# A change to a kernel

A Trainium2 kernel in raw Bass. Each change is traced through the code before it is run; then its result is given, and at the end why.

## The inputs

From the reference program:

~~~python
kernel_name = 'mk_vit_tower_d2_tok_img768_r4_ec25e6'
~~~

The reference program's inputs, by name, type and shape:

~~~text
x: float32 [16, 3, 96, 96]
L0_tok_ln1_g: float32 [768]
L0_tok_ln1_b: float32 [768]
L0_tok_W: float32 [768, 192]
L0_tok_b: float32 [192]
L0_tok_ln2_g: float32 [192]
L0_tok_ln2_b: float32 [192]
L0_tok_cls_token: float32 [192]
L0_tok_pos_embed: float32 [1, 37, 192]
L0_attn_log_slope: float32 [12]
L0_attn_Wq: float32 [192, 192]
L0_attn_Wk: float32 [192, 192]
L0_attn_Wv: float32 [192, 192]
L0_attn_Wo: float32 [192, 192]
L0_attn_Wg1: float32 [192, 16]
L0_attn_Wg2: float32 [16, 192]
L0_attn_ln_w: float32 [192]
L0_attn_ln_b: float32 [192]
L0_ffn_norm1_w: float32 [192]
L0_ffn_w_qkv: float32 [192, 1152]
L0_ffn_w_out: float32 [768, 192]
L0_ffn_norm2_w: float32 [192]
L0_ffn_w_router: float32 [192, 16]
L0_ffn_w_gate_up: float32 [16, 192, 768]
L0_ffn_w_down: float32 [16, 384, 192]
L1_attn_w_qkv: float32 [576, 192]
L1_attn_g_qkv: float32 [192]
L1_attn_w_proj: float32 [192, 192]
L1_attn_g_proj: float32 [192]
L1_ffn_gate_weight: float32 [8, 192]
L1_ffn_gate_bias: float32 [8]
L1_ffn_w1: float32 [8, 128, 192]
L1_ffn_w2: float32 [8, 192, 128]
L1_ffn_w3: float32 [8, 128, 192]
L1_ffn_sw1: float32 [128, 192]
L1_ffn_sw2: float32 [192, 128]
L1_ffn_sw3: float32 [128, 192]
~~~

## The kernel

This version passes the check below. Parts that the changes do not touch are left out, as marked.

~~~python
from contextlib import ExitStack
import numpy as np
import concourse.bass as bass
from concourse import mybir
ALU = mybir.AluOpType
ACT = mybir.ActivationFunctionType
AX = mybir.AxisListType
F32 = mybir.dt.float32
BF16 = mybir.dt.bfloat16
U32 = mybir.dt.uint32
IMAGES = 16
PATCHES = 36
SEQ = PATCHES + 1
PER_TILE = 3
ROWS = PER_TILE * SEQ
TILES = -(-IMAGES // PER_TILE)
GROUP = 3
GROUPS = TILES // GROUP
COLS = GROUP * ROWS
TOKENS = IMAGES * SEQ
E = 192
KH = E // 2
PD = 768
PCH = PD // 128
HEADS = 12
HD1 = E // HEADS
HD2 = 64
KV = 3
REP = HEADS // KV
EXPERTS0, FF0 = 16, 384
EXPERTS1, FF1 = 8, 128
MASKED = -1e30
MAGIC = 1.5 * 2.0 ** 23
RING = 4
BLOCK = 128
ASSIGNED = 2 * TOKENS
BLOCKS = (ASSIGNED + EXPERTS0 * (BLOCK - 1)) // BLOCK
OVERFLOW = BLOCKS - EXPERTS0
MORE = -(-TOKENS // BLOCK) - 1
SLOTS = BLOCKS * BLOCK
STAGES = {"first": range(EXPERTS0 + 3), "late": range(EXPERTS0 + 3, BLOCKS)}
CONST_PARTS = (("ident", 128), ("swap", 128), ("causal", ROWS), ("block", ROWS), ("ahead", ROWS),
# ... lines 43 to 46 left out
CONST_AT = {}
# ... lines 48 to 51 left out
CONST_WIDTH = _at
LN_PATCH, LN_EMBED, LN_H0, LN_DECAY, LN_H1, RMS_GQA, RMS_MOE, LN_H2, RMS_TERN, RMS_PROJ, LN_H3 = range(11)
NORMS = 11
NORM_ORDER = ([(LN_PATCH, g) for g in range(GROUPS)]
# ... lines 56 to 60 left out
EPS = {n: 1e-6 if n in (RMS_GQA, RMS_MOE) else 1e-5 for n in range(NORMS)}
def live_cols(g):
    return min(COLS, TOKENS - g * COLS)
class Semaphores(dict):
    def __init__(self, nc, ctx):
        super().__init__()
        self.nc, self.ctx = nc, ctx
    def __missing__(self, name):
        self[name] = self.ctx.enter_context(self.nc.semaphore(name))
        return self[name]
def vit_tower(nc, consts, patches, w_patch, ln1_gb, rows_e, pos_rows, cls_rows, slopes, wqk1, wv1, wo1, wg1, wg2,
              norm_cols, wqk2, wv2, wout2, wrouter0, w_gate_up, w_down, w_tern, g_tern, w_gate1, gate_bias,
              w13, w2, out):
    with ExitStack() as ctx:
        S = Semaphores(nc, ctx)
        def sb(name, shape, dt=F32):
            return ctx.enter_context(nc.sbuf_tensor(name, shape, dt))
        c_sb = sb("consts_sb", [128, CONST_WIDTH])
        xs_dram = nc.dram_tensor("xs_dram", (TOKENS, E), F32, kind="Internal").ap()
        ys_dram = nc.dram_tensor("ys_dram", (2 * TOKENS + SLOTS, E), F32, kind="Internal").ap()
# ... lines 81 to 97 left out
        UP_SLOTS, DOWN_SLOTS = 3, 4
        def const(name, rows=128):
            at, width = CONST_AT[name]
            return c_sb[0:rows, at:at + width]
# ... lines 102 to 117 left out
        def part(area, at, rows, pattern, **sizes):
            n = 1
            for size in sizes.values():
                n *= size
            return area[0:rows, at:at + n].rearrange(f"rows ({pattern}) -> rows {pattern}", **sizes)
# ... lines 123 to 143 left out
        PB = 3
        area_e = sb("area_e", [128, 2 * PB * HEADS * ROWS])
        p_buf = part(area_e, 0, ROWS, "s p n", s=PB, p=HEADS, n=ROWS)
# ... lines 147 to 155 left out
        nmax = sb("nmax", [ROWS, TILES, HEADS])
# ... lines 157 to 182 left out
        XB, YB = 4, 3
# ... lines 184 to 196 left out
        q_scale = sb("q_scale", [ROWS, TILES])
# ... lines 198 to 210 left out
        psum = [ctx.enter_context(nc.psum_tensor(f"slot{n}", [128, 2, 512], F32)) for n in range(RING)]
        def by_tile(slot, width=E, rows=ROWS):
            return slot[:].rearrange("p b (s x) -> p (b s) x", s=2)[0:rows, 0:GROUP, 0:width]
        def tile_cols(t):
            return slice(t * ROWS, (t + 1) * ROWS)
        def group_tiles(g):
            return range(g * GROUP, (g + 1) * GROUP)
        def gt(g):
            return slice(g * GROUP, (g + 1) * GROUP)
        def gcols(g, n=COLS):
            return slice(g * COLS, g * COLS + n)
        def on_tiles(ap, n=GROUP):
            return ap.unsqueeze(1).to_broadcast([ap.shape[0], n, ap.shape[1]])
        def along(ap, n):
            return ap.unsqueeze(2).to_broadcast([ap.shape[0], ap.shape[1], n])
        slot_of = {}
        ring = {"uses": 0, "freed": [[] for _ in range(RING)]}
        def take(pe, key, *freed_by):
            n = ring["uses"] % RING
            for s, value in ring["freed"][n]:
                pe.wait_ge(S[s], value)
            ring["freed"][n] = list(freed_by)
            ring["uses"] += 1
            slot_of[key] = psum[n]
            return psum[n]
        def nth(norm, g):
            return NORM_ORDER.index((norm, g)) + 1
        def late_needed(engine):
            used = engine.value_load(used_u[0:1, 0:1], min_val=0, max_val=OVERFLOW)
            return used > len(STAGES["first"]) - EXPERTS0
        block = ctx.enter_context(nc.Block())
        @block.tensor
        def _(pe):
            mm, tr = nc.tensor.matmul, nc.tensor.transpose
            def rows_to_columns(src, g, key, ready, *freed_by):
                slot = take(pe, key, *freed_by)
                for c in range(2):
                    for i, t in enumerate(group_tiles(g)):
                        last = tr(slot[0:KH, c, i * ROWS:(i + 1) * ROWS], src[:, t, c * KH:(c + 1) * KH],
                                  ident[0:ROWS, 0:ROWS])
                last.then_inc(S[ready], 1)
            def project_rows(lhs, w, g, key, ready, *freed_by):
                slot = take(pe, key, *freed_by)
                for i, t in enumerate(group_tiles(g)):
                    for c in range(2):
                        last = mm(by_tile(slot, w.shape[2])[:, i, :], lhs[:, c, tile_cols(t)], w[:, c, :],
                                  start=(c == 0), stop=(c == 1))
                last.then_inc(S[ready], 1)
# ... lines 259 to 303 left out
            def energies(t):
                for jp in range(2):
                    slot = take(pe, ("energy", t, jp), ("energy_decayed", 2 * t + jp + 1))
                    for m in range(3):
                        for b in range(2):
                            r = 32 * (2 * jp + b)
                            last = mm(slot[0:ROWS, b, m * ROWS:(m + 1) * ROWS], qk1[r:r + 32, 1, m, tile_cols(t)],
                                      qk1[r:r + 32, 0, m, tile_cols(t)], start=True, stop=True)
                    last.then_inc(S["energy_done"], 1)
            def decay_values(t):
                slot = take(pe, ("decay_out", t), ("o1_gated", t + 1))
                pe.wait_ge(S["energy_decayed"], 2 * t + 2)
                for m in range(3):
                    for j in range(4):
                        at = t * E + (4 * m + j) * HD1
                        last = mm(slot[32 * j:32 * j + 32, 0, m * ROWS:(m + 1) * ROWS], v1_wide[:, at:at + 32],
                                  p_buf[:, t % PB, j * 3 + m, :], start=True, stop=True)
                last.then_inc(S["decay_out_done"], 1)
            pe.wait_ge(S["v1_silu"], GROUPS)
            pe.wait_ge(S["v1_edge"], 1)
            def project_out1(g):
                pe.wait_ge(S["o1_gated"], 3 * g + 3)
                slot = take(pe, ("attn1", g), ("attn1_normed", g + 1))
                for i, t in enumerate(group_tiles(g)):
                    for m in range(3):
                        last = mm(by_tile(slot)[:, i, :], o1_c[:, m, tile_cols(t)], wo1_sb[:, m, :],
                                  start=(m == 0), stop=(m == 2))
                last.then_inc(S["attn1_done"], 1)
# ... lines 332 to 340 left out
            def project_qk2(g, u):
                n = 4 * g + u
                slot = take(pe, ("qk2", g, u), ("qk2_raw", n + 1))
                for b in range(2):
                    for c in range(2):
                        last = mm(slot[:, b, 0:COLS], wqk2_sb[:, c, 2 * u + b, :], x_t[:, c, gcols(g)],
                                  start=(c == 0), stop=(c == 1))
                last.then_inc(S["qk2_done"], 1)
            def swap_qk2(g, u):
                n = 4 * g + u
                pe.wait_ge(S["qk2_raw"], n + 1)
                slot = take(pe, ("swap", g, u), ("qk2_sin", n + 1))
                for b in range(2):
                    last = mm(slot[:, b, 0:COLS], const("swap"), raw[:, n % 2, b, :], start=True, stop=True)
                last.then_inc(S["qk2_swapped"], 1)
# ... lines 356 to 368 left out
            def masked_scores2(t):
                for u, heads in enumerate((REP, 2)):
                    slot = take(pe, ("score2", t, u), ("probs", 2 * t + u + 1))
                    for b in range(2):
                        mm(slot[0:ROWS, b, 0:heads * ROWS], ident_bf[0:ROWS, 0:ROWS],
                           on_tiles(causal_bf[:], heads), start=True, stop=False, skip_group_check=True)
                    for i in range(heads):
                        for b in range(2):
                            q, k = (i, 6) if u == 0 else (4 + i, 7)
                            r = 64 * b
                            last = mm(slot[0:ROWS, b, i * ROWS:(i + 1) * ROWS], qk2[r:r + 64, q, tile_cols(t)],
                                      qk2[r:r + 64, k, tile_cols(t)], start=False, stop=True, skip_group_check=True)
                    last.then_inc(S["score_done"], 1)
            def turn_probs(base, t):
                for u, heads in enumerate((8, 4)):
                    n = base + t
                    slot = take(pe, ("probs_t", n, u), ("probs_t_dve" if u == 0 else "probs_t_act", n + 1))
                    if base == 0:
                        pe.wait_ge(S["probs_scaled"], 2 * n + u + 1)
                    else:
                        pe.wait_ge(S["probs"], 2 * n + 2)
                    for i in range(heads):
                        last = tr(slot[0:ROWS, i // 4, (i % 4) * ROWS:(i % 4 + 1) * ROWS],
                                  p_buf[:, (TILES + n) % PB, 8 * u + i, :], ident[0:ROWS, 0:ROWS])
                    last.then_inc(S["probs_turned"], 1)
            def attend2(t):
                pe.wait_ge(S["probs_t_dve"], t + 1)
                pe.wait_ge(S["probs_t_act"], t + 1)
                slot = take(pe, ("attend2", t), ("o2_t_ready", t + 1))
                for b, at, heads, kvs in ((0, 0, 4, (0, 1)), (1, 8, 2, (2, 2))):
                    for half, kv in enumerate(kvs):
                        first = at + half * heads
                        last = mm(slot[64 * half:64 * half + 64, b, 0:heads * ROWS], v2[:, t, kv, :],
                                  pt_buf[:, t % PB, first:first + heads, :], start=True, stop=True)
                last.then_inc(S["attended"], 1)
            def project_out2(g):
                pe.wait_ge(S["o2_t_ready"], 3 * g + 3)
                slot = take(pe, ("attn2", g), ("hh_ready", g + 1))
                for i, t in enumerate(group_tiles(g)):
                    for c in range(6):
                        last = mm(by_tile(slot)[:, i, :], o2_t[:, c, tile_cols(t)], wout2_sb[:, c, :],
                                  start=(c == 0), stop=(c == 5))
                last.then_inc(S["attn2_done"], 1)
# ... lines 412 to 429 left out
            def feed_up(n, w, columns):
                for part in range(2):
                    slot = take(pe, ("ff", n, part), ("ff_silu" if part == 0 else "ff_hidden", n + 1))
                    for c in range(2):
                        for g in range(GROUPS):
                            last = mm(slot[:, g, 0:live_cols(g)], w(c, part), columns[:, c, gcols(g, live_cols(g))],
                                      start=(c == 0), stop=(c == 1))
                    last.then_inc(S["ff_up"], 1)
            def feed_down(n, down, pieces, hidden_after):
                for g in range(GROUPS):
                    slot = take(pe, ("down", n, g), ("ff_added", GROUPS * n + g + 1))
                    pe.wait_ge(S["ff_hidden"], hidden_after)
                    for i, t in enumerate(group_tiles(g)):
                        rows = min(ROWS, TOKENS - t * ROWS)
                        for c in range(pieces):
                            last = mm(by_tile(slot, rows=rows)[:, i, :], hid[:, n % 2, c, t * ROWS:t * ROWS + rows],
                                      down[:, c, :], start=(c == 0), stop=(c == pieces - 1))
                    last.then_inc(S["ff_down"], 1)
# ... lines 448 to 469 left out
                def turn_block(n):
                    pe.wait_ge(S[f"{when}_in{n % XB}"], 16 * (n // XB + 1))
                    slot = take(pe, (when, "turned", n), (f"{when}_columns", n + 1))
                    for c in range(2):
                        last = tr(slot[0:KH, 0, c * BLOCK:(c + 1) * BLOCK], xb[:, n % XB, c * KH:(c + 1) * KH], ident)
                    last.then_inc(S[f"{when}_turned"], 1)
                def block_up(n):
                    pe.wait_ge(S[f"{when}_columns"], n + 1)
                    pe.wait_ge(S[f"{when}_up_loaded{n % UP_SLOTS}"], 16 * (n // UP_SLOTS + 1))
                    slot = take(pe, (when, "up", n), (f"{when}_hidden", n + 1))
                    for gate_or_up in range(2):
                        for m in range(FF0 // 128):
                            at = gate_or_up * FF0 + m * 128
                            for c in range(2):
                                last = mm(slot[:, gate_or_up, m * BLOCK:(m + 1) * BLOCK],
                                          wgu_sb[:, n % UP_SLOTS, c, at:at + 128], xb_t[:, n % 2, c, :],
                                          start=(c == 0), stop=(c == 1))
                        last.then_inc(S[f"{when}_up"], 1)
                def block_down(n):
                    pe.wait_ge(S[f"{when}_hidden"], n + 1)
                    pe.wait_ge(S[f"{when}_down_loaded{n % DOWN_SLOTS}"], 16 * (n // DOWN_SLOTS + 1))
                    slot = take(pe, (when, "down", n), (f"{when}_out", n + 1))
                    for c in range(3):
                        last = mm(slot[:, 0, 0:E], hid_t[:, n % 2, c, :], wdn_sb[:, n % DOWN_SLOTS, c, :],
                                  start=(c == 0), stop=(c == 2))
                    last.then_inc(S[f"{when}_down"], 1)
# ... lines 496 to 502 left out
                        block_down(n - 1)
                pe.wait_ge(S[f"{when}_out"], len(blocks))
                ring["freed"] = [[] for _ in range(RING)]
            pe.wait_ge(S["slots_ready"], 1)
            late = late_needed(pe)
            run_blocks("first")
            with pe.If(late):
                run_blocks("late")
            def turn_ints(g, n):
                pe.wait_ge(S["quantised"], n + 1)
                slot = take(pe, ("ints_t", n), ("ints_t_ready", n + 1))
                view = slot[:].bitcast(BF16)
                for c in range(2):
                    for i, t in enumerate(group_tiles(g)):
                        last = tr(view[0:KH, c, i * 112:i * 112 + ROWS], q_int[:, t, c * KH:(c + 1) * KH],
                                  ident_bf[0:ROWS, 0:ROWS])
                last.then_inc(S["ints_turned"], 1)
            def project_ints(g):
                turn_ints(g, g)
                slot = take(pe, ("dq", g), ("dq_ready", g + 1))
                for i, t in enumerate(group_tiles(g)):
                    pe.wait_ge(S["diag_ready"], t + 1)
                    last = mm(slot[:, 0, i * ROWS:(i + 1) * ROWS], ones[0:ROWS, :], diag[:, t % 2, :],
                              start=True, stop=True)
                    last.then_inc(S["dq_done"], 1)
                pe.wait_ge(S["tern_ready"], 1)
                pe.wait_ge(S["ints_t_ready"], g + 1)
                for m in range(3):
                    slot = take(pe, ("qk3", g, m), ("k3_scaled", 3 * g + m + 1), ("q3_copied", 3 * g + m + 1))
                    for b in range(2):
                        for c in range(2):
                            at = b * 384 + m * 128
                            last = mm(slot[:, b, 0:COLS], tern[:, c, at:at + 128], q_int_t[:, c, gcols(g)],
                                      start=(c == 0), stop=(c == 1))
                    last.then_inc(S["qk3_done"], 1)
                project_rows(q_int_t, tern[:, :, 768:960], g, ("v3", g), "v3_done", ("v3_scaled", g + 1))
            def masked_scores3(t):
                n = TILES + t
                for jp in range(2):
                    slot = take(pe, ("score3", t, jp), ("below_max", 2 * t + jp + 1))
                    for b in range(2):
                        mm(slot[0:ROWS, b, 0:COLS], ident_bf[0:ROWS, 0:ROWS], on_tiles(block_bf[:], 3),
                           start=True, stop=False, skip_group_check=True)
                    for m in range(3):
                        for b in range(2):
                            r = 32 * (2 * jp + b)
                            last = mm(slot[0:ROWS, b, m * ROWS:(m + 1) * ROWS], qk3[r:r + 32, 0, m, tile_cols(t)],
                                      qk3[r:r + 32, 1, m, tile_cols(t)], start=False, stop=True, skip_group_check=True)
                    last.then_inc(S["score_done"], 1)
            def attend3(t):
                n = TILES + t
                pe.wait_ge(S["probs_t_dve"], n + 1)
                pe.wait_ge(S["probs_t_act"], n + 1)
                slot = take(pe, ("attend3", t), ("o3_columns", t + 1))
                for m in range(3):
                    for j in range(4):
                        p = 3 * j + m
                        at = (t * HEADS + 4 * m + j) * (HD1 + 1)
                        last = mm(slot[32 * j:32 * j + 32, 0, m * ROWS:(m + 1) * ROWS], v3_wide[:, at:at + 32],
                                  pt_buf[:, n % PB, p, :], start=True, stop=True)
                last.then_inc(S["attended"], 1)
            def turn_back3(t):
                pe.wait_ge(S["o3_columns"], t + 1)
                slot = take(pe, ("o3_rows", t), ("o3_scaled", t + 1))
                for m in range(3):
                    last = tr(slot[0:ROWS, 0, m * 128:(m + 1) * 128], o3_c[:, t % 2, m * ROWS:(m + 1) * ROWS], ident)
                last.then_inc(S["o3_turned"], 1)
            project_ints(0)
            for t in range(TILES):
                if t == 1:
                    project_ints(1)
                pe.wait_ge(S["k3_scaled"], 3 * (t // GROUP) + 3)
                pe.wait_ge(S["q3_copied"], 3 * (t // GROUP) + 3)
                pe.wait_ge(S["v3_scaled"], t // GROUP + 1)
                masked_scores3(t)
                if t >= 1:
                    turn_probs(TILES, t - 1)
                if t >= 2:
                    attend3(t - 2)
                if t >= 3:
                    turn_back3(t - 3)
            def project_out3(g):
                pe.wait_ge(S["ints_t_ready"], 2 + g + 1)
                project_rows(q_int_t, tern[:, :, 960:1152], g, ("attn3", g), "attn3_done", ("h3_ready", g + 1))
# ... lines 587 to 598 left out
            def w13(n):
                return lambda c, part: w13_sb[:, c, order[n], part * FF1:(part + 1) * FF1]
            shared = []
            for g in range(GROUPS):
                pe.wait_ge(S["x_normed"], 6 + g + 1)
                rows_to_columns(xn, g, ("x4_t", g), "x_turned", ("x_t_ready", 4 + g + 1))
                if not shared:
                    shared = [take(pe, ("ff", 0, part), ("ff_silu" if part == 0 else "ff_hidden", 1)) for part in range(2)]
                pe.wait_ge(S["x_t_ready"], 4 + g + 1)
                for part in range(2):
# ... lines 609 to 620 left out
        def _(sp):
            def load(dst, src, sem):
                sp.dma_start(dst, src).then_inc(S[sem], 16)
# ... lines 624 to 646 left out
            def expert_of(b):
                return b if b < EXPERTS0 else overflow_expert[b - EXPERTS0]
            def load_up(when, n):
                if n < len(STAGES[when]):
                    if n >= UP_SLOTS:
                        sp.wait_ge(S[f"{when}_up"], 2 * (n - UP_SLOTS + 1))
                    load(wgu_sb[:, n % UP_SLOTS], w_gate_up[expert_of(STAGES[when][n])].rearrange("(c p) n -> p c n", p=KH),
                         f"{when}_up_loaded{n % UP_SLOTS}")
            def load_down(when, n):
                if n < len(STAGES[when]):
                    if n >= DOWN_SLOTS:
                        sp.wait_ge(S[f"{when}_down"], n - DOWN_SLOTS + 1)
                    load(wdn_sb[:, n % DOWN_SLOTS], w_down[expert_of(STAGES[when][n])].rearrange("(c p) n -> p c n", p=128),
                         f"{when}_down_loaded{n % DOWN_SLOTS}")
            def first_weights(when):
                for n in range(UP_SLOTS):
                    load_up(when, n)
                    load_down(when, n)
            def stream_blocks(when):
                for n in range(len(STAGES[when])):
                    load_up(when, n + UP_SLOTS)
                    load_down(when, n + UP_SLOTS)
# ... lines 669 to 705 left out
            def power(norm, g):
                pool.wait_ge(S["norm_var"], nth(norm, g))
                nc.gpsimd.tensor_tensor(rstd[:, norm, gt(g)], ve[:, norm, gt(g)], half_neg[:, gt(g)],
                                        ALU.pow).then_inc(S["norm_rstd"], 1)
# ... lines 710 to 729 left out
            nc.gpsimd.tensor_copy(before_bf[:], const("before"))
# ... lines 731 to 762 left out
                def gather(n):
                    if n < len(blocks):
                        if n >= XB:
                            pool.wait_ge(S[f"{when}_turned"], n - XB + 1)
                        nc.gpsimd.indirect_dma_start(
                            xb[:, n % XB, :], None, xs_dram,
                            bass.IndirectOffsetOnAxis(ap=source_u[:, blocks[n]:blocks[n] + 1], axis=0)).then_inc(
                                S[f"{when}_in{n % XB}"], 16)
# ... lines 771 to 790 left out
        def _(act):
            fn = nc.scalar.activation
            act.wait_ge(S["ln1_loaded"], 16)
            for g in range(GROUPS):
                for u in range(PCH // 2):
                    act.wait_ge(S["patch_turned"], 3 * g + u + 1)
                    for b in ((1,) if g == 0 else (0, 1)):
                        c = 2 * u + b
                        fn(patch_t[:, c, gcols(g)], slot_of[("patch_t", g, u)][:, b, 0:COLS], ACT.Identity,
                           scale=ln1_sb[:, 0, c:c + 1], bias=ln1_sb[:, 1, c:c + 1]).then_inc(S["patch_t_act"], 1)
            act.wait_ge(S["consts_loaded"], 16)
            act.wait_ge(S["slopes_loaded"], 16)
            for hd in range(HEADS):
                last = fn(decay[:, hd % 4, hd // 4, :], const("ahead", ROWS), ACT.Exp, scale=slope_sb[:, hd:hd + 1])
            last.then_inc(S["decay_exp"], 1)
            def columns(key, turned, n, g, dst, ready):
                act.wait_ge(S[turned], n)
                fn(dst[:, :, gcols(g)], slot_of[key][0:KH, :, 0:COLS], ACT.Copy).then_inc(S[ready], 1)
            for g in range(GROUPS):
                columns(("x0_t", g), "x_turned", g + 1, g, x_t, "x_t_ready")
                for m in range(3):
                    act.wait_ge(S["qk1_done"], 3 * g + m + 1)
                    fn(qk1[:, :, m, gcols(g)], slot_of[("qk1", g, m)][:, :, 0:COLS], ACT.Silu).then_inc(S["qk1_silu"], 1)
                act.wait_ge(S["v1_done"], g + 1)
                fn(v1[:, gt(g), :], by_tile(slot_of[("v1", g)]), ACT.Silu).then_inc(S["v1_silu"], 1)
                act.wait_ge(S["g1_done"], g + 1)
                fn(g1_t[:, gcols(g)], slot_of[("g1", g)][0:KH, 0, 0:COLS], ACT.Copy).then_inc(S["g1_copied"], 1)
                for u, parts in enumerate((slice(0, 2), slice(2, 3))):
                    act.wait_ge(S["gate1_done"], 2 * g + u + 1)
                    fn(gate1[:, parts, gcols(g)], slot_of[("gate1", g, u)][:, 0:2 - u, 0:COLS], ACT.Tanh,
                       scale=0.5).then_inc(S["gate1_tanh"], 1)
            act.wait_ge(S["norm_cols_loaded"], 16)
            for g in range(GROUPS):
                act.wait_ge(S["x_turned"], 2 + g + 1)
                for c in range(2):
                    last = fn(x_t[:, c, gcols(g)], slot_of[("x1_t", g)][0:KH, c, 0:COLS], ACT.Copy,
                              scale=ncol_sb[:, c, 0:1])
                last.then_inc(S["x_t_ready"], 1)
                for u in range(4):
                    n = 4 * g + u
                    act.wait_ge(S["qk2_done"], n + 1)
                    if n >= 2:
                        act.wait_ge(S["qk2_swapped"], n - 1)
                        act.wait_ge(S["qk2_cos"], n - 1)
                    fn(raw[:, n % 2], slot_of[("qk2", g, u)][:, :, 0:COLS], ACT.Copy).then_inc(S["qk2_raw"], 1)
                act.wait_ge(S["v2_done"], g + 1)
                src = by_tile(slot_of[("v2", g)])
                for i, t in enumerate(group_tiles(g)):
                    last = fn(v2[:, t, :, :], src[:, i, :].rearrange("p (k d) -> p k d", k=KV), ACT.Copy)
                last.then_inc(S["v2_copied"], 1)
            def exps(n, unit, heads, src):
                act.wait_ge(S["nmax_ready"], 2 * n + unit + 1)
                if n >= PB:
                    act.wait_ge(S["probs_turned"], 2 * (n - PB + 1))
                for i in range(heads):
                    at = 8 * unit + i
                    last = fn(p_buf[:, (TILES + n) % PB, at, :], src(i), ACT.Exp, bias=nmax[:, n, at:at + 1],
                              accum_out=rsum[:, n, at:at + 1])
                last.then_inc(S["probs"], 1)
            def turned_probs(n):
                act.wait_ge(S["probs_turned"], 2 * n + 2)
                if n >= PB:
                    act.wait_ge(S["attended"], n - PB + 1)
                fn(pt_buf[:, n % PB, 8:12, :], slot_of[("probs_t", n, 1)][0:ROWS, 0, 0:4 * ROWS].rearrange(
                    "p (i x) -> p i x", x=ROWS), ACT.Copy).then_inc(S["probs_t_act"], 1)
            def columns2(t):
                act.wait_ge(S["attended"], t + 1)
                for b, c in enumerate((slice(0, 4), slice(4, 6))):
                    heads = 4 - 2 * b
                    last = fn(o2_t[:, c, tile_cols(t)], slot_of[("attend2", t)][:, b, 0:heads * ROWS].rearrange(
                        "p (i n) -> p i n", n=ROWS), ACT.Copy)
                last.then_inc(S["o2_t_ready"], 1)
# ... lines 863 to 873 left out
            for g in range(GROUPS):
                act.wait_ge(S["x_turned"], 4 + g + 1)
                for c in range(2):
                    last = fn(m_t[:, c, gcols(g)], slot_of[("m_t", g)][0:KH, c, 0:COLS], ACT.Copy,
                              scale=ncol_sb[:, c, 1:2])
                last.then_inc(S["m_t_ready"], 1)
            act.wait_ge(S["top0_ready"], 1)
            fn(pair_w[:, 1, :], rt[0][:, :, 0], ACT.Exp).then_inc(S["router_exp"], 1)
            def run_blocks(when):
                blocks = STAGES[when]
                def block_columns(n):
                    act.wait_ge(S[f"{when}_turned"], n + 1)
                    if n >= 2:
                        act.wait_ge(S[f"{when}_up"], 2 * (n - 1))
                    for c in range(2):
                        last = fn(xb_t[:, n % 2, c, :], slot_of[(when, "turned", n)][0:KH, 0, c * BLOCK:(c + 1) * BLOCK],
                                  ACT.Copy, scale=ncol_sb[:, c, 1:2])
                    last.then_inc(S[f"{when}_columns"], 1)
                block_columns(0)
                for n in range(len(blocks)):
                    if n + 1 < len(blocks):
                        block_columns(n + 1)
                    act.wait_ge(S[f"{when}_up"], 2 * n + 1)
                    if n >= 2:
                        act.wait_ge(S[f"{when}_hidden"], n - 1)
                    fn(sb_silu[:, n % 2, :], slot_of[(when, "up", n)][:, 0, 0:3 * BLOCK],
                       ACT.Silu).then_inc(S[f"{when}_silu"], 1)
            act.wait_ge(S["slots_ready"], 1)
            late = late_needed(act)
            run_blocks("first")
            with act.If(late):
                run_blocks("late")
            def silu(n):
                act.wait_ge(S["ff_up"], 2 * n + 1)
                if n >= 2:
                    act.wait_ge(S["ff_hidden"], n - 1)
                for g in range(GROUPS):
                    last = fn(silu_buf[:, n % 2, gcols(g, live_cols(g))], slot_of[("ff", n, 0)][:, g, 0:live_cols(g)],
                              ACT.Silu)
                last.then_inc(S["ff_silu"], 1)
            def int_columns(n, g):
                act.wait_ge(S["ints_turned"], n + 1)
                view = slot_of[("ints_t", n)][:].bitcast(BF16)
                for c in range(2):
                    last = fn(q_int_t[:, c, gcols(g)].rearrange("p (i x) -> p i x", x=ROWS),
                              view[0:KH, c, 0:3 * 112].rearrange("p (i x) -> p i x", x=112)[:, :, 0:ROWS], ACT.Copy)
                last.then_inc(S["ints_t_ready"], 1)
            def scales_and_queries(g):
                int_columns(g, g)
                act.wait_ge(S["dq_done"], 3 * g + 3)
                fn(dq[:, gcols(g)], slot_of[("dq", g)][:, 0, 0:COLS], ACT.Copy).then_inc(S["dq_ready"], 1)
                for m in range(3):
                    act.wait_ge(S["qk3_done"], 3 * g + m + 1)
                    fn(qk3[:, 0, m, gcols(g)], slot_of[("qk3", g, m)][:, 0, 0:COLS], ACT.Copy).then_inc(S["q3_copied"], 1)
            def columns3(t):
                act.wait_ge(S["attended"], TILES + t + 1)
                if t >= 2:
                    act.wait_ge(S["o3_turned"], t - 1)
                fn(o3_c[:, t % 2, :], slot_of[("attend3", t)][:, 0, 0:COLS], ACT.Copy).then_inc(S["o3_columns"], 1)
            for g in range(GROUPS):
                scales_and_queries(g)
            for t in range(TILES):
                n = TILES + t
                for jp in range(2):
                    act.wait_ge(S["below_max"], 2 * t + jp + 1)
                    p = p_buf[:, (TILES + n) % PB, 6 * jp:6 * jp + 6, :]
                    fn(p, p, ACT.Exp, scale=q_scale[:, t:t + 1]).then_inc(S["probs"], 1)
                if t >= 1:
                    turned_probs(TILES + t - 1)
                if t >= 2:
                    columns3(t - 2)
            turned_probs(2 * TILES - 1)
            columns3(TILES - 2)
            columns3(TILES - 1)
            for g in range(GROUPS):
                int_columns(2 + g, g)
            for g in range(GROUPS):
                columns(("x4_t", g), "x_turned", 6 + g + 1, g, x_t, "x_t_ready")
            silu(0)
            for g in range(GROUPS):
                act.wait_ge(S["logits1_done"], g + 1)
                fn(lg[:, gt(g), 0:EXPERTS1], by_tile(slot_of[("logits1", g)], EXPERTS1),
                   ACT.Sigmoid).then_inc(S["logits1_sigmoid"], 1)
            for n in range(1, EXPERTS1 + 1):
                silu(n)
        @block.vector
        def _(dve):
            v = nc.vector
            link = {"n": 0}
            def after(ins):
                link["n"] += 1
                ins.then_inc(S["dve_step"], 1)
                dve.wait_ge(S["dve_step"], link["n"])
            def statistics(norm, g, src, square=False, pieces=1, rms=None, plain=True, begun=0):
                width = src.shape[2] // pieces
                for i, t in enumerate(group_tiles(g)):
                    if i < begun:
                        continue
                    for p in range(pieces):
                        last = v.bn_stats(stats[:, t, p, :], src[:, i, p * width:(p + 1) * width])
                after(last)
                for t in group_tiles(g):
                    last = v.bn_aggr(mv[:, norm, t, :], stats[:, t, 0:pieces, :].rearrange("p a b -> p (a b)"))
                after(last)
                if square:
                    after(v.tensor_tensor(vt[:, norm, gt(g)], mv[:, norm, gt(g), 0], mv[:, norm, gt(g), 0], ALU.mult))
# ... lines 980 to 987 left out
            def normalise(norm, g, dst, src, centre=True, rms=None):
                scale = norm if rms is None else rms
                dve.wait_ge(S["norm_rstd"], nth(scale, g))
                for i, t in enumerate(group_tiles(g)):
                    r = rstd[:, scale, t:t + 1]
                    if centre:
                        last = v.tensor_scalar(dst[:, i, :], src[:, i, :], mv[:, norm, t, 0:1], r, ALU.subtract, ALU.mult)
                    else:
                        last = v.tensor_scalar(dst[:, i, :], src[:, i, :], r, None, ALU.mult)
                return last
# ... lines 998 to 1032 left out
            def gated(t):
                dve.wait_ge(S["decay_out_done"], t + 1)
                dve.wait_ge(S["gate1_tanh"], 2 * (t // GROUP) + 2)
                v.scalar_tensor_tensor(o1_c[:, :, tile_cols(t)], gate1[:, :, tile_cols(t)], 1.0,
                                       slot_of[("decay_out", t)][:, 0, 0:COLS].rearrange("p (m n) -> p m n", m=3),
                                       ALU.add, ALU.mult).then_inc(S["o1_gated"], 1)
            def decayed(t):
                for jp in range(2):
                    dve.wait_ge(S["energy_done"], 2 * t + jp + 1)
                    if t >= PB:
                        dve.wait_ge(S["decay_out_done"], t - PB + 1)
                    v.tensor_tensor(p_buf[:, t % PB, 6 * jp:6 * jp + 6, :].rearrange("p (b m) n -> p b (m n)", b=2),
                                    slot_of[("energy", t, jp)][0:ROWS, :, 0:COLS],
                                    decay[:, 2 * jp:2 * jp + 2].rearrange("p b m n -> p b (m n)"),
                                    ALU.mult).then_inc(S["energy_decayed"], 1)
            def decay_norm_statistics(g):
                dve.wait_ge(S["attn1_done"], g + 1)
                statistics(LN_DECAY, g, by_tile(slot_of[("attn1", g)]))
            def h1_and_statistics(g):
                last = normalise(LN_DECAY, g, z0[:, gt(g), :], by_tile(slot_of[("attn1", g)]))
                last.then_inc(S["attn1_normed"], 1)
                dve.wait_ge(S["attn1_normed"], g + 1)
                after(v.tensor_tensor(z0[:, gt(g), :], z0[:, gt(g), :], on_tiles(re_sb[:, 3, :]), ALU.mult))
                dve.wait_ge(S["h0_shifted"], g + 1)
                v.tensor_tensor(h[1][:, gt(g), :], h[1][:, gt(g), :], z0[:, gt(g), :], ALU.add).then_inc(S["h1_ready"], 1)
                dve.wait_ge(S["h1_ready"], g + 1)
                statistics(LN_H1, g, h[1][:, gt(g), :], rms=RMS_GQA)
            def gqa_rows(g):
                normalise(LN_H1, g, xn[:, gt(g), :], h[1][:, gt(g), :], rms=RMS_GQA).then_inc(S["x_normed"], 1)
            def x2_rows(g):
                normalise(LN_H1, g, x2[:, gt(g), :], h[1][:, gt(g), :]).then_inc(S["x2_ready"], 1)
# ... lines 1064 to 1099 left out
            def negative_max(n, unit, src, per):
                dve.wait_ge(S["score_done"], 2 * n + unit + 1)
                at = (8 if n < TILES else 6) * unit
                dst = nmax[:, n % TILES, at:at + 2 * per].rearrange("p (b i) -> p b i", b=2)
                return v.tensor_reduce(dst, src, AX.X, ALU.max, negate=True)
            def turned_probs(n):
                dve.wait_ge(S["probs_turned"], 2 * n + 1)
                if n >= PB:
                    dve.wait_ge(S["attended"], n - PB + 1)
                v.tensor_copy(pt_buf[:, n % PB, 0:8, :].rearrange("p (b i) x -> p b (i x)", b=2),
                              slot_of[("probs_t", n, 0)][0:ROWS, :, 0:4 * ROWS]).then_inc(S["probs_t_dve"], 1)
            def scaled_probs(t, u):
                dve.wait_ge(S["probs"], 2 * t + u + 1)
                heads = slice(8 * u, 8 + 4 * u)
                after(v.reciprocal(rsum[:, t, heads], rsum[:, t, heads]))
                p = p_buf[:, t % PB, heads, :]
                v.tensor_tensor(p, p, along(rsum[:, t:t + 1, heads].rearrange("p t h -> p (t h)"), ROWS),
                                ALU.mult).then_inc(S["probs_scaled"], 1)
# ... lines 1118 to 1182 left out
            def spread(ap, n):
                return ap.unsqueeze(2).to_broadcast([ROWS, 2 * TILES, n])
# ... lines 1185 to 1247 left out
            def hidden(n, buffer, piece):
                dve.wait_ge(S["ff_silu"], n + 1)
                dve.wait_ge(S["ff_up"], 2 * n + 2)
                for g in range(GROUPS):
                    cols = gcols(g, live_cols(g))
                    last = v.tensor_tensor(hid[:, buffer, piece, cols], silu_buf[:, n % 2, cols],
                                           slot_of[("ff", n, 1)][:, g, 0:live_cols(g)], ALU.mult)
                last.then_inc(S["ff_hidden"], 1)
            def add_expert(n, dst, weight):
                for g in range(GROUPS):
                    dve.wait_ge(S["ff_down"], GROUPS * n + g + 1)
                    for i, t in enumerate(group_tiles(g)):
                        rows = min(ROWS, TOKENS - t * ROWS)
                        last = v.scalar_tensor_tensor(dst[0:rows, t, :], by_tile(slot_of[("down", n, g)], rows=rows)[:, i, :],
                                                      weight(t, rows), dst[0:rows, t, :], ALU.mult, ALU.add)
                    last.then_inc(S["ff_added"], 1)
            def gained(g, norm, src, gain, centre):
                for i, t in enumerate(group_tiles(g)):
                    if centre:
                        last = v.scalar_tensor_tensor(qa[:, t, :], src[:, i, :], mv[:, norm, t, 0:1], gt_sb[:, gain, :],
                                                      ALU.subtract, ALU.mult)
                    else:
                        last = v.tensor_tensor(qa[:, t, :], src[:, i, :], gt_sb[:, gain, :], ALU.mult)
                after(last)
                return v.tensor_reduce(amax[:, gt(g), 0:1], qa[:, gt(g), :], AX.X, ALU.max, apply_absolute_value=True)
            def quantise(g, n, scale):
                k = n // 2
                after(v.tensor_tensor(amax[:, gt(g), 0], amax[:, gt(g), 0], scale, ALU.mult))
                after(v.tensor_scalar(amax[:, gt(g), 1:2], amax[:, gt(g), 0:1], 1e-5, 1.0 / 127.0, ALU.max, ALU.mult))
                after(v.reciprocal(amax[:, gt(g), 2:3], amax[:, gt(g), 1:2]))
                v.tensor_scalar(amax[:, gt(g), 3:4], amax[:, gt(g), 1:2], tern_mean[0:ROWS, k:k + 1], None, ALU.mult)
                after(v.tensor_tensor(amax[:, gt(g), 2], amax[:, gt(g), 2], scale, ALU.mult))
                for t in group_tiles(g):
                    last = v.tensor_scalar(qb[:, t, :], qa[:, t, :], amax[:, t, 2:3], 127.0, ALU.mult, ALU.min)
                after(last)
                after(v.tensor_scalar(qb[:, gt(g), :], qb[:, gt(g), :], -128.0, MAGIC, ALU.max, ALU.add))
                v.tensor_scalar(q_int[:, gt(g), :], qb[:, gt(g), :], MAGIC, None, ALU.subtract).then_inc(S["quantised"], 1)
            def h2_rows(g):
                dve.wait_ge(S[f"tokens_back{g}"], 32 if g == 0 else 64)
                for k in range(2):
                    for t in group_tiles(g):
                        rows = min(ROWS, TOKENS - t * ROWS)
                        last = v.scalar_tensor_tensor(h[2][0:rows, t, :], yg[0:rows, k, t, :], pair_w[0:rows, k, t:t + 1],
                                                      h[2][0:rows, t, :], ALU.mult, ALU.add)
                    after(last)
                statistics(LN_H2, g, h[2][:, gt(g), :], rms=RMS_TERN, plain=False)
                after(gained(g, LN_H2, h[2][:, gt(g), :], 0, centre=True))
            def quantised_rows(g):
                dve.wait_ge(S["norm_rstd"], nth(RMS_TERN, g))
                quantise(g, g, rstd[:, RMS_TERN, gt(g)])
                v.tensor_scalar(q_scale[:, gt(g)], amax[:, gt(g), 3], HD1 ** -0.5, None, ALU.mult)
                for t in group_tiles(g):
                    if t >= 2:
                        dve.wait_ge(S["dq_done"], t - 1)
                    v.tensor_scalar(diag[:, t % 2, :], ident[0:ROWS, 0:ROWS], amax[:, t, 3:4], None,
                                    ALU.mult).then_inc(S["diag_ready"], 1)
            def keys_and_values3(g):
                dve.wait_ge(S["dq_ready"], g + 1)
                for m in range(3):
                    dve.wait_ge(S["qk3_done"], 3 * g + m + 1)
                    v.tensor_tensor(qk3[:, 1, m, gcols(g)], slot_of[("qk3", g, m)][:, 1, 0:COLS], dq[:, gcols(g)],
                                    ALU.mult).then_inc(S["k3_scaled"], 1)
                dve.wait_ge(S["v3_done"], g + 1)
                src = by_tile(slot_of[("v3", g)])
                for i, t in enumerate(group_tiles(g)):
                    last = v.tensor_scalar(v3[:, t, :, 0:HD1], src[:, i, :].rearrange("p (k d) -> p k d", k=HEADS),
                                           amax[:, t, 3:4], None, ALU.mult)
                last.then_inc(S["v3_scaled"], 1)
            def below_max3(t):
                n = TILES + t
                if n >= PB:
                    dve.wait_ge(S["probs_turned"], 2 * (n - PB + 1))
                for jp in range(2):
                    src = slot_of[("score3", t, jp)][0:ROWS, :, 0:COLS].rearrange("p b (i x) -> p b i x", x=ROWS)
                    after(negative_max(n, jp, src, 3))
                    heads = slice(6 * jp, 6 * jp + 6)
                    v.tensor_tensor(p_buf[:, (TILES + n) % PB, heads, :].rearrange("p (b i) x -> p b i x", b=2), src,
                                    nmax[:, t, heads].rearrange("p (b i) -> p b i", b=2).unsqueeze(3).to_broadcast(
                                        [ROWS, 2, 3, ROWS]), ALU.add).then_inc(S["below_max"], 1)
            def scaled3(t):
                dve.wait_ge(S["o3_turned"], t + 1)
                src = slot_of[("o3_rows", t)][0:ROWS, 0, 0:384].rearrange("p (i d) -> p i d", d=32)
                after(v.reciprocal(rsum[:, t, :], src[:, :, HD1]))
                v.tensor_tensor(o3[:, t, :].rearrange("p (i d) -> p i d", d=HD1), src[:, :, 0:HD1],
                                along(rsum[:, t, :], HD1), ALU.mult).then_inc(S["o3_scaled"], 1)
            h2_rows(0)
            quantised_rows(0)
            v.memset(v3[:, :, :, HD1:HD1 + 1], 1.0)
            v.memset(v3_wide[:, TILES * HEADS * (HD1 + 1):], 0.0)
            h2_rows(1)
            keys_and_values3(0)
            quantised_rows(1)
            below_max3(0)
            keys_and_values3(1)
            for t in range(TILES):
                if t >= 1:
                    below_max3(t)
                if t >= 1:
                    turned_probs(TILES + t - 1)
                if t >= 3:
                    scaled3(t - 3)
            turned_probs(2 * TILES - 1)
            dve.wait_ge(S["o3_scaled"], 3)
            statistics(RMS_PROJ, 0, o3[:, gt(0), :], square=True)
            def quantised_projection(g):
                dve.wait_ge(S["norm_rstd"], nth(RMS_PROJ, g))
                quantise(g, 2 + g, rstd[:, RMS_PROJ, gt(g)])
            def h3_rows(g):
                dve.wait_ge(S["attn3_done"], g + 1)
                src = by_tile(slot_of[("attn3", g)])
                for i, t in enumerate(group_tiles(g)):
                    last = v.scalar_tensor_tensor(h[3][:, t, :], src[:, i, :], amax[:, t, 3:4], h[2][:, t, :],
                                                  ALU.mult, ALU.add)
                last.then_inc(S["h3_ready"], 1)
                dve.wait_ge(S["h3_ready"], g + 1)
                statistics(LN_H3, g, h[3][:, gt(g), :])
# ... lines 1364 to 1384 left out
            def two_largest(values, width, hot):
                for t in range(TILES):
                    last = v.max(top[:, t, :], values[:, t, 0:8])
                after(last)
                for t in range(TILES):
                    last = v.max_index(top_i[:, t, :], top[:, t, :], values[:, t, 0:8])
                after(last)
                after(v.tensor_copy(top_f[:], top_i[:, :, 0:2]))
                numbers = on_tiles(const("iota", ROWS)[:, 0:width], TILES)
                v.tensor_tensor(hot, numbers, along(top_f[:, :, 0], width), ALU.is_equal)
                after(v.tensor_tensor(rt[3][:, :, 0:width], numbers, along(top_f[:, :, 1], width), ALU.is_equal))
                after(v.tensor_tensor(hot, hot, rt[3][:, :, 0:width], ALU.add))
# ... lines 1397 to 1409 left out
            for n in range(1, EXPERTS1 + 2):
                if n <= EXPERTS1:
                    hidden(n, n % 2, 0)
                if n == 1:
                    add_expert(0, h[3], lambda t, rows: 1.0)
                else:
                    dve.wait_ge(S["ff_added"], GROUPS * (n - 1))
                    add_expert(n - 1, h[3], lambda t, rows: comb1[0:rows, t, n - 2:n - 1])
def constants():
    c = np.zeros((128, CONST_WIDTH), np.float32)
    def put(name, value):
        at, width = CONST_AT[name]
        c[:value.shape[0], at:at + width] = value.reshape(value.shape[0], width)
# ... lines 1423 to 1455 left out
_OUT = (IMAGES, SEQ, E)
def kernel(**inputs):
# ... lines 1458 to 1463 left out
    def channels_first(w):
        return w.reshape(16, 16, 3, -1).transpose(2, 0, 1, 3).reshape(PD, -1)
# ... lines 1466 to 1469 left out
    def padded_heads(w):
        p = np.zeros((w.shape[0], HEADS, 32), np.float32)
        p[:, :, :HD1] = w.reshape(w.shape[0], HEADS, HD1)
        return p.reshape(w.shape[0], 3, 128)
# ... lines 1474 to 1510 left out
    for name, value in arrays.items():
        arrays[name] = value = np.ascontiguousarray(value)
        args.append(nc.dram_tensor(name, value.shape, mybir.dt.from_np(value.dtype), kind="ExternalInput").ap())
    out = nc.dram_tensor("out", (TOKENS, E), F32, kind="ExternalOutput").ap()
# ... lines 1515 to 1518 left out
~~~

## The check

Each version is built for the chip and then run in the instruction-level simulator with its race detector on. The run must end, and the outputs must be finite and agree with the reference within bounds. A version can fail by a data race, a semaphore race, a deadlock, NaN or inf, wrong values, a read of memory that it has not written, or a refusal by the build. The simulator fills memory that was never written with NaN and refuses most reads of bytes that still belong to an earlier tile.

## Change 1, to the kernel above

~~~diff
--- before.py
+++ after.py
@@ -539,7 +539,7 @@
             def masked_scores3(t):
                 n = TILES + t
                 for jp in range(2):
-                    slot = take(pe, ("score3", t, jp), ("below_max", 2 * t + jp + 1))
+                    slot = take(pe, ("score3", t, jp), ("below_max", 2 * t + 1) if jp == 0 else ("probs", 2 * n + 2))
                     for b in range(2):
                         mm(slot[0:ROWS, b, 0:COLS], ident_bf[0:ROWS, 0:ROWS], on_tiles(block_bf[:], 3),
                            start=True, stop=False, skip_group_check=True)
@@ -930,14 +930,23 @@
                 if t >= 2:
                     act.wait_ge(S["o3_turned"], t - 1)
                 fn(o3_c[:, t % 2, :], slot_of[("attend3", t)][:, 0, 0:COLS], ACT.Copy).then_inc(S["o3_columns"], 1)
-            for g in range(GROUPS):
-                scales_and_queries(g)
+            def exps3(t):
+                n = TILES + t
+                act.wait_ge(S["below_max"], 2 * t + 1)
+                p = p_buf[:, (TILES + n) % PB, 0:6, :]
+                fn(p, p, ACT.Exp, scale=q_scale[:, t:t + 1]).then_inc(S["probs"], 1)
+                act.wait_ge(S["below_max"], 2 * t + 2)
+                for i in range(6):
+                    last = fn(p_buf[:, (TILES + n) % PB, 6 + i, :],
+                              slot_of[("score3", t, 1)][0:ROWS, i // 3, (i % 3) * ROWS:(i % 3 + 1) * ROWS], ACT.Exp,
+                              bias=nmax[:, t, 6 + i:7 + i], scale=q_scale[:, t:t + 1])
+                last.then_inc(S["probs"], 1)
+            scales_and_queries(0)
+            exps3(0)
+            scales_and_queries(1)
             for t in range(TILES):
-                n = TILES + t
-                for jp in range(2):
-                    act.wait_ge(S["below_max"], 2 * t + jp + 1)
-                    p = p_buf[:, (TILES + n) % PB, 6 * jp:6 * jp + 6, :]
-                    fn(p, p, ACT.Exp, scale=q_scale[:, t:t + 1]).then_inc(S["probs"], 1)
+                if t >= 1:
+                    exps3(t)
                 if t >= 1:
                     turned_probs(TILES + t - 1)
                 if t >= 2:
@@ -1321,6 +1330,10 @@
                     src = slot_of[("score3", t, jp)][0:ROWS, :, 0:COLS].rearrange("p b (i x) -> p b i x", x=ROWS)
                     after(negative_max(n, jp, src, 3))
                     heads = slice(6 * jp, 6 * jp + 6)
+                    if jp == 1:
+                        v.tensor_scalar(nmax[:, t, heads], nmax[:, t, heads], q_scale[:, t:t + 1], None,
+                                        ALU.mult).then_inc(S["below_max"], 1)
+                        continue
                     v.tensor_tensor(p_buf[:, (TILES + n) % PB, heads, :].rearrange("p (b i) x -> p b i x", b=2), src,
                                     nmax[:, t, heads].rearrange("p (b i) -> p b i", b=2).unsqueeze(3).to_broadcast(
                                         [ROWS, 2, 3, ROWS]), ALU.add).then_inc(S["below_max"], 1)
~~~

### Trace

1. The diff, hunk by hunk.
   - PE `masked_scores3`: the jp=0 slot is still freed by `below_max` 2t+1. The jp=1 slot is now freed by `probs` 2n+2 with n = 6+t. This touches the four-slot PSUM ring.
   - ACT: `exps3(t)` is new. It does one in-place Exp on p_buf heads 0:6, then six Exps from the `score3` jp=1 PSUM slot into p_buf heads 6..11, with bias `nmax` and scale `q_scale`. `exps3(0)` moves between `scales_and_queries(0)` and `scales_and_queries(1)`.
   - DVE `below_max3`: jp=1 now multiplies `nmax` by `q_scale` in place and increments `below_max`. The p_buf add for that half is gone.

2. Semaphore totals. `exps` increments `probs` twice for each n in 0..5, giving 12. `exps3(0)` brings it to 13 and 14, `exps3(3)` to 19 and 20, `exps3(5)` to 23 and 24. The new release for t=0 is 2·6+2 = 14, for t=3 it is 20, and for t=5 it is 24. Each equals the count after the last PSUM read of that tile. `turn_probs` waits for the same 2n+2. `below_max` still rises by two per tile, all from DVE; `probs` rises only from ACT. No wait can be met by another engine's increment.

3. Does the new release close a cycle around tile 0? Ring uses counted from `project_ints(0)`: ints_t0=1, dq0=2, qk3(0,0..2)=3,4,5, v3_0=6, score(0,0)=7, score(0,1)=8, ints_t1=9, dq1=10, qk3(1,0..2)=11,12,13, v3_1=14.
   - Use 9 waits for the readers of 5 (`k3_scaled` 3, `q3_copied` 3); use 10 waits for `v3_scaled` 1. Both come from group 0 work.
   - Use 12 waits for the readers of 8, so for `probs` 14 from `exps3(0)`. ACT issues this before `scales_and_queries(1)`.
   - `exps3(0)` needs `below_max` 2. DVE reaches `below_max3(0)` only after `quantised_rows(1)`, whose t=5 step waits for `dq_done` 4.
   - PE produces `dq_done` 4 in `project_ints(1)` after `turn_ints(1, 1)`, before `pe.wait_ge(S["ints_t_ready"], g + 1)`. Its inputs are `quantised` 2 and `diag_ready` 4, both already issued by DVE.
   - So dq_done 4 leads to below_max 1,2, then probs 14, then ACT `int_columns(1, 1)`, then `ints_t_ready` 2, then uses 11, 12 and 13. Use 14 waits for `dq_ready` 2, which ACT gives after `dq_done` 6.
   
   The chain has no loop, and the moved ACT call is what keeps it open.

4. Later ring trips. t=1: scores 15,16 need the qk3(1,0) and qk3(1,1) readers; turn_probs 17,18 need those of qk3(1,2) and v3_1. t=2: score 19 needs `below_max` 3, score 20 needs `probs` 16 from `exps3(1)`, which is ACT's first work at t=1. Turns 21,22 need both turned copies of tile 0; attend3(0)=23 needs `below_max` 5.
   
   t=3: score 24 needs `probs` 18. ACT gives it at t=2 in `exps3(2)`, before `columns3(0)`. Score 25 needs DVE's copy of tile 1. Turn 27 needs `o3_columns` 1. Attend 28 needs `below_max` 7. turn_back3(0)=29 needs `probs` 20 from `exps3(3)`, which needs only `below_max` 7 and 8; DVE gives those before it waits for `o3_turned` 1 in `scaled3(0)`.
   
   t=5: scores 36,37 need the uses 32,33 copies, given at t=4; turns 38,39 need `o3_columns` 3 and `o3_scaled` 2; turn_back3(2)=41 needs `probs` 24 from `exps3(5)`. ACT at t=5 starts with that, after `columns3(2)` at t=4, whose `attended` 9 was issued at use 34. No cycle appears.

5. Who orders ACT's new write into p_buf heads 6..11? The removed DVE write followed `dve.wait_ge(S["probs_turned"], 2 * (n - PB + 1))`. For n=6 that is 8, which covers n=3 in buffer (6+3)%3=0, the same buffer as (6+6)%3. For n=9 it is 14, covering n=6. For n=11 it is 18, covering n=8. The DVE wait still stands before both jp turns, and ACT waits for `below_max` 2t+1 and 2t+2, incremented by later DVE instructions. Old PE reads and old DVE writes in `scaled_probs` are therefore ordered before the ACT write. The following PE transpose waits for the full `probs` count.

6. PSUM access. DVE's `negative_max` reads both banks of the jp=1 slot and is closed by `after`. The scaling of nmax follows and its increment releases ACT, so ACT and DVE never read that slot together. The Trainium skill's PSUM page counts even two overlapping reads on one bank and quadrant as a collision, so this order matters. PE rewrites the slot only after `last.then_inc(S["probs"], 1)`. The single increment on the sixth Exp covers the first five, since the PSUM page gives ACT a strict FIFO queue. The PE matmuls are still released to readers by `score_done`.

7. `nmax` and `q_scale`. `after(negative_max(...))` separates the reduce write from the in-place multiply. `q_scale[:, gt(g)]` is written in `quantised_rows(g)` without its own `after`. Could it be stale for the new DVE scalar operand? For tile 0, `h2_rows(1)` and many `after` waits lie between; for tile 3, the reduce's `after` alone waits for a later DVE instruction in the strict FIFO. ACT's view of it comes through `below_max`. nmax[:, t, 6..11] is next read by ACT after 2t+2 and no printed later line rewrites it. The old GQA readers of nmax lie before `probs`, hence before tile turns DVE already waited on.

8. Values. The reduce has `negate=True`, so nmax = −max. The old result was exp(q_scale·(s−max)). The new one is exp(q_scale·s + q_scale·(−max)), ACT's `func(scale*in + bias)`. Head map: the reduce's destination starts at 6·unit as (b i); the new loop reads bank i//3, columns (i%3)·111, with bias column 6+i and p_buf head 6+i. These match the removed add's `(b i)` mapping. Masked entries near −1e30 stay hugely negative. The rounding of the product with max is common to a row and cancels in the division by the ones column in `scaled3`. Only the fused rounding remains, which is small.

9. Legality. `nmax[:, t, 6 + i:7 + i]` and `q_scale[:, t:t + 1]` are [111,1] operands, as in `exps` and the patch activation. Input is [111,111] inside one bank, output fp32 SBUF. The DVE multiply is SBUF to SBUF with a pointer scalar. `slot_of[("score3", t, 1)]` is filled by the tensor block, built before the scalar block. No allocation grows.

10. Forecast: no fault was traced. The riskiest new access is ACT's read of the jp=1 score slot while the ring wants it back. It is closed by the release `("probs", 2 * n + 2)`, and deadlock is avoided by `exps3(0)` standing before `scales_and_queries(1)`. These counts rest partly on left-out calls of `exps`.

Verdict before the run: it passes the check (chance of passing: 93 in 100).

### Result

The version passed the check. It also gave the right result on a Trainium2 chip.

## Why change 1 passed

A near version deadlocked:

~~~text
DeadlockException: Deadlock detected!
simulate(): machine quiescent with 54 timeline(s) still parked — deadlock:
  core 0 I-1600: parked on SemWait { wait: SyncWait { sync_type: semaphore, id: 137, ant_name: Some("probs"), wait_mode: sem_ge_imm, wait_value: Some(14), wait_reg: None }, receive_overhead_ns: 29 }
  core 0 I-2496: parked on SemWait { wait: SyncWait { sync_type: semaphore, id: 217, ant_name: Some("ff_added"), wait_mode: sem_ge_imm, wait_value: Some(17), wait_reg: None }, receive_overhead_ns: 0 }
  core 0 I-2804: parked on SemWait { wait: SyncWait { sync_type: semaphore, id: 237, ant_name: Some("norm_var"), wait_mode: sem_ge_imm, wait_value:
~~~

From that version to this one:

~~~diff
--- before.py
+++ after.py
@@ -931,7 +931,5 @@
                     act.wait_ge(S["o3_turned"], t - 1)
                 fn(o3_c[:, t % 2, :], slot_of[("attend3", t)][:, 0, 0:COLS], ACT.Copy).then_inc(S["o3_columns"], 1)
-            for g in range(GROUPS):
-                scales_and_queries(g)
-            for t in range(TILES):
+            def exps3(t):
                 n = TILES + t
                 act.wait_ge(S["below_max"], 2 * t + 1)
@@ -944,4 +942,10 @@
                               bias=nmax[:, t, 6 + i:7 + i], scale=q_scale[:, t:t + 1])
                 last.then_inc(S["probs"], 1)
+            scales_and_queries(0)
+            exps3(0)
+            scales_and_queries(1)
+            for t in range(TILES):
+                if t >= 1:
+                    exps3(t)
                 if t >= 1:
                     turned_probs(TILES + t - 1)
~~~

The change holds tile 0's second score slot until `probs` 14. Counted from `project_ints(0)`, that slot is use 8 of the four-slot ring. Its next owner is use 12, `("qk3", 1, 1)` in `project_ints(1)`. ACT must therefore finish tile 0's Exps before it waits for that projection. The order `scales_and_queries(0)`, `exps3(0)`, `scales_and_queries(1)` does this. `exps3(0)` needs only `below_max` 1 and 2. DVE reaches these after `dq_done` 4, which PE gives before it takes use 11.

The near version ran both `scales_and_queries` calls first. There ACT waits for `qk3_done` 5, which PE gives only after taking use 12, while PE waits for `probs` 14, which only the later `exps3(0)` gives. The message prints exactly that wait: `"probs"`, value 14, on I-1600, likely PE's `take`. ACT's wait is not in the printed part of the message. The parked `ff_added` 17 and `norm_var` waits likely sit downstream. The rule is in the code: `take` waits for the release of the use four back.

The data stay ordered because DVE's `nmax` multiply carries `below_max` 2t+2 after the closed reduce, and ACT waits for it before reading the slot.

The trace in hindsight. The forecast was right. Step 3 decided it: uses 8 and 12, `probs` 14, `dq_done` 4 and the moved `exps3(0)` all recount. The ring numbers of step 4 up to use 41, and the `probs_turned` values 8, 14 and 18 of step 5, recount too. Step 2's 12 `probs` increments before tile 0 rest partly on left-out calls of `exps`. Step 6 infers from the ACT FIFO that the sixth Exp's increment covers the first five; the page gives queue order there and states completion order only for matmuls. The simulator pass with its race detector settles that doubt for the simulator, and the one chip run gave the right result. The near version's message confirms the cycle that step 3 ruled out.

To carry over. When a PSUM ring slot's release moves to a later consumer on another engine, find the use one ring length later. Check that the releasing engine does the releasing work before it waits on anything that use must produce.
